# A change to a kernel

A Trainium2 kernel in Tile. Each change is traced through the code before it is run; then its result is given, and at the end why.

## The inputs

The reference program's inputs, by name, type and shape:

~~~text
x: float32 [8, 128, 512]
itok_B_2_6: int32 [8]
itok_B_3_7: int32 [8]
itok_Bx16_0_63: int32 [8, 16]
itok_B_207_1644: int32 [8]
itok_B_0_7: int32 [8]
L0_cond_W_gate: float32 [1376, 512]
L0_cond_W_up: float32 [1376, 512]
L0_cond_W_down: float32 [512, 1376]
L0_cond_A_gate: float32 [1, 16, 16, 512]
L0_cond_B_gate: float32 [1, 16, 1376, 16]
L0_cond_A_up: float32 [1, 16, 16, 512]
L0_cond_B_up: float32 [1, 16, 1376, 16]
L0_cond_A_down: float32 [1, 16, 16, 1376]
L0_cond_B_down: float32 [1, 16, 512, 16]
L0_ffn_base_W: float32 [512, 512]
L0_ffn_router_W: float32 [8, 512]
L0_ffn_lora_A: float32 [8, 512, 16]
L0_ffn_lora_B: float32 [8, 16, 512]
L1_cond_A: float32 [8, 512, 16]
L1_cond_B: float32 [8, 16, 512]
L1_ffn_A: float32 [8, 16, 512]
L1_ffn_B: float32 [8, 512, 16]
L1_ffn_Wr: float32 [8, 512]
L1_ffn_br: float32 [8]
L2_cond_Wq: float32 [4096, 512]
L2_cond_Wk: float32 [1024, 512]
L2_cond_Wv: float32 [1024, 512]
L2_cond_Wo: float32 [512, 4096]
L2_cond_q_norm_w: float32 [128]
L2_cond_k_norm_w: float32 [128]
L2_cond_k_cache: float32 [64, 32, 8, 128]
L2_cond_v_cache: float32 [64, 32, 8, 128]
L2_ffn_W: float32 [512, 512]
L2_ffn_b: float32 [512]
L2_ffn_A: float32 [512, 32]
L2_ffn_Bmat: float32 [32, 512]
L2_ffn_LiMEs: float32 [8, 32]
L3_cond_W: float32 [512, 512]
L3_cond_Wr: float32 [8, 512]
L3_cond_A: float32 [8, 16, 512]
L3_cond_B: float32 [8, 512, 16]
L3_ffn_A_w: float32 [512, 512]
L3_ffn_B_w: float32 [512, 512]
L3_ffn_Wq_w: float32 [16, 512]
L3_ffn_keys: float32 [64, 16]
~~~

## The kernel

This version passes the check below. Parts that the changes do not touch are left out, as marked.

~~~python
import itertools
import math
from contextlib import ExitStack
from types import SimpleNamespace
import concourse.bass as bass
import concourse.tile as tile
from concourse import bass_isa, mybir
from concourse._compat import with_exitstack
F32 = mybir.dt.float32
I32 = mybir.dt.int32
AF = mybir.ActivationFunctionType
ALU = mybir.AluOpType
AX = mybir.AxisListType
PSUM = bass.MemoryType.PSUM
P = 128
NB = 8
NT = NB * P
D = 512
DC = D // P
TG = NT // 512
FF = 1376
NF = (FF + P - 1) // P
HQ, HK, HD = 32, 8, 128
L = 512
LK = L + P
NQ = 8
GK = HK // NQ
REP = HQ // HK
# ... lines 29 to 33 left out
TWO_PI = 2.0 * math.pi
# ... lines 35 to 40 left out
def forward(ctx: ExitStack, tc: tile.TileContext, a: dict, out: bass.AP):
    nc = tc.nc
    pe, act, dve, pool, sp = nc.tensor, nc.scalar, nc.vector, nc.gpsimd, nc.sync
    def mm(o, lhsT, rhs, start, stop):
        pe.matmul(o, lhsT, rhs, start=start, stop=stop)
    const = ctx.enter_context(tc.tile_pool(name="const", bufs=1))
    xpool = ctx.enter_context(tc.tile_pool(name="xpool", bufs=1))
    ypool = ctx.enter_context(tc.tile_pool(name="ypool", bufs=1))
    c1 = ExitStack()
    ew = c1.enter_context(tc.tile_pool(name="ew", bufs=2, side="right"))
    ex = {"sm": c1.enter_context(tc.tile_pool(name="sm", bufs=2, side="right"))}
# ... lines 52 to 57 stand in the diff
    st = cg.enter_context(tc.tile_pool(name="st", bufs=2))
    def gate_weights(f, by=sp, parts=(slice(0, DC),)):
        fw = min(P, FF - f * P)
        fs = slice(f * P, f * P + fw)
        ws = [st.tile([P, DC, P], F32, tag="w" + n, name=f"w{n}_{f}") for n in "gu"]
        for cs in parts:
            for n, w in zip("gu", ws):
                by.dma_start(w[:, cs, :fw], a[f"W{n}T"].rearrange("(c p) o -> p c o", p=P)[:, cs, fs])
        return ws
    ids0_i = const.tile([P, NB], I32, tag="lora_ids_i", name="lora_ids_i")
    for c in range(DC):
        for t in (slice(0, 256), slice(256, 512)) if c == 0 else (slice(0, 512),):
            sp.dma_start(x[:, c, t], a["xT"][c * P : (c + 1) * P, t])
        if c == 0:
            first = gate_weights(0, act, (slice(0, 1), slice(1, 2), slice(2, DC)))
        if c == 1:
            sp.dma_start(ids0_i, a["lora_ids"].partition_broadcast(P))
    sp.dma_start(x[:, :, 512:NT], a["xT"].rearrange("(c p) t -> p c t", p=P)[:, :, 512:NT])
# ... lines 76 to 78 left out
    nought = w0.tile([P, NT // 4], F32, tag="tdm", name="nought")
    dve.memset(nought, 0.0)
    ramp = w0.tile([P, P], F32, tag="ramp", name="ramp")
# ... lines 82 to 89 left out
    within32 = w0.tile([P, 32], F32, tag="within32", name="within32")
# ... lines 91 to 103 left out
    ident = const.tile([P, P], F32, tag="ident", name="ident")
    block16 = const.tile([P, 8], F32, tag="block16", name="block16")
    dve.tensor_scalar(block16, eight, p_div16, None, ALU.is_equal)
    def ints(name, n, where=const):
# ... lines 108 to 113 left out
    def rows(name, n, where=const):
# ... lines 115 to 143 left out
    bias3 = const.tile([P, NB, 8], F32, tag="bias3", name="bias3")
# ... lines 145 to 171 left out
    def load_small(dst_pool, name, shape, src, tag=None, bufs=None):
# ... lines 173 to 176 left out
    def chunks(ap):
        return ap.rearrange("(c p) o -> p c o", p=P)
    HB = NB // TG
    def experts(tag, wmr, topk, mult, bias, wB, base, yT, evac, mid_of=None, width=136):
# ... lines 181 to 186 left out
        def mids(g, bank):
            m = sm.tile([P, HB, width], F32, tag="mid", name=f"mid_{tag}_{g}")
            for j in range(HB // 2):
                ps = bank([P, 2, width], f"midp_{tag}_{g}_{j}")
                for i in range(2):
                    t0 = (g * HB + 2 * j + i) * P
# ... lines 193 to 236 left out
        def mix(g, bank):
            pt = bank([P, HB, P], f"midTp_{tag}_{g}")
# ... lines 239 to 267 left out
    with c0:
        psp = c0.enter_context(tc.tile_pool(name="psp", bufs=8, space=PSUM))
# ... lines 270 to 276 left out
        idle = psp.tile([P, NT // 4], F32, tag="mm", name="idle")
        for _ in range(5):
            mm(idle, nought[:, 0:P], nought, True, True)
        Ag, Au = gathered("Ag", D), gathered("Au", D)
        Bg, Bu = gathered("Bg", FF), gathered("Bu", FF)
        Ad, Bd = gathered("Ad", FF), gathered("Bd", D)
# ... lines 283 to 287 left out
                ps = psp.tile([P, 4, P], F32, tag="mm", name=f"{name}_{q}")
# ... lines 289 to 297 left out
        def quarter(j):
            return slice(j * NT // 4, (j + 1) * NT // 4)
        def slot(j):
            return slice(j * 32, (j + 1) * 32)
        def mmq(o, lhsT, rhs, start, stop):
            pe.matmul(o, lhsT, rhs, start=start, stop=stop, skip_group_check=True)
        def bank(name):
            return psp.tile([P, 2, NT // 4], F32, tag="mm", name=name)
# ... lines 306 to 358 left out
        def gates_by_seven(f, A, meanwhile):
# ... lines 360 to 365 left out
            def new(name, g):
                return st.tile([P, NT // 4], F32, tag=f"{name}{g}", name=f"{name}_{f}_{g}", bufs=1)[:fw]
            B = []
            for g in range(TG):
                b11, _, b21, b22 = token_blocks(g)
                t1, t2, t3, t4 = (xs[:, g, k] for k in range(4))
                one, two, six = (bank(f"{n}_{f}_{g}")[:fw] for n in ("g1", "g2", "g6"))
# ... lines 373 to 413 left out
        NH = NF // 2
        wd = []
        def down_loaded():
            for k in range(2):
# ... lines 418 to 425 left out
                wd.append(t)
# ... lines 427 to 438 left out
        def h_sums(g, t, held=lambda: None):
            (b11, b12), (b21, b22) = (
                [h[:, NH * i : NH * (i + 1), quarter(2 * g + j)] for j in range(2)] for i in range(2)
# ... lines 442 to 445 left out
            held((b11, b21, b22, t1, t2, b12, t4))
            kept(dve.tensor_tensor(b12, b22, b12, ALU.subtract))
        kept = tc.keep_in_program_order
        with tc.issue_after(rows_known.ins):
            for g in range(TG):
                token_sums(g)
            A = weight_sums(1, second, dve)
        banks = gates(0, first, lora_in)
        lora_gates(0, banks)
        rot, angles, turn_angles = rotary(tc, rp, w0, lens, part, rows, kept)
        tabled = tables()
        for f in range(1, NF):
# ... lines 458 to 460 left out
            if f == 2:
                down_loaded()
            if f == NF // 2:
                AW = [down_weights(0, wop.tile([P, 3, NH, P], F32, tag="os", name="wds_0"))]
        cg.close()
# ... lines 466 to 471 stand in the diff
                mm(ps, wb1T[:, c, :], wmr1[:, c, :], c == 0, c == DC - 1)
            act.copy(w11, ps)
        tdm = w0.tile([P, NT // 4], F32, tag="tdm", name="tdm")
        def lora_down(AdT):
            ps = bank("td")
            for f in range(NF):
                fw = min(P, FF - f * P)
                for j in range(4):
                    mmq(ps[slot(j), 0, :], AdT[:fw, f, slot(j)], h[:fw, f, quarter(j)], f == 0, f == NF - 1)
            pair_masked(tdm, ps[:, 0, :])
        class Down:
            def __init__(self, g, k):
                self.g, self.k = g, k
                self.even, self.odd = (bank(f"dn_{g}_{k}_{j}") for j in range(2))
                self.p1, self.u = (
                    st.tile([P, NT // 4], F32, tag=n, name=f"{n}_dn_{g}_{k}") for n in ("dp", "du")
# ... lines 488 to 490 left out
            def into(self, o, l, r, start=False):
                for f in range(NH):
                    mmq(o, l[:, f, :], r[:, f, :], start and f == 0, False)
            def begin(self):
                a11, b11 = AW[self.k][0], HB_[self.g][0]
                self.into(self.even[:, 0], a11, b11, True)
                kept(act.copy(self.p1, self.even[:, 0]))
            def go_on(self):
# ... lines 499 to 511 left out
                for (i, j), ps in self.c.items():
                    mmq(ps, wd[self.k][:last, 2 * NH, i * P : (i + 1) * P],
                        h[:last, 2 * NH, quarter(2 * self.g + j)], False, False)
            def lora(self):
                for (i, j), ps in self.c.items():
                    o, q = 2 * self.k + i, 2 * self.g + j
                    mmq(ps, Bd[slot(q), o * P : (o + 1) * P], tdm[slot(q), :], False, True)
            def out(self):
                for (i, j), ps in self.c.items():
                    y = y0[:, 2 * self.k + i, quarter(2 * self.g + j)]
                    if (i, j) == (0, 0):
                        act.copy(y, ps)
# ... lines 524 to 526 left out
            return psp.tile(shape, F32, tag="mm", name=name)
        HB_ = []
        downs = [Down(0, k) for k in range(2)]
        def meanwhile(blocks):
            HB_.append(blocks)
            wT = transposed(wb1, D, "wb1T", tag="AgT")
            downs[0].begin()
            ranks_to_ranks(wT)
            AW.append(down_weights(1, st.tile([P, 3, NH, P], F32, tag="wds", name="wds_1", bufs=1)))
            AT = transposed(Ad, FF, "AdT", tag="Bg")
            downs[1].begin()
            lora_down(AT)
        h_sums(0, ypool.tile([P, 3, NH, NT // 4], F32, tag="y", name="hs_0"), meanwhile)
# ... lines 540 to 545 stand in the diff
        for d in downs:
            d.out()
        turn_angles()
        downs = [Down(1, k) for k in range(2)]
        downs[0].begin()
        downs[0].go_on()
        mids0, route0, mix0, outs0 = experts("l0", wmr0, "probs", 2.0, None, wB0, base0, y0, add_to_x)[:4]
# ... lines 553 to 560 left out
    ww = ctx.enter_context(tc.tile_pool(name="ww", bufs=1))
    psa = ExitStack()
    with psa:
        c2 = psa.enter_context(ExitStack())
        ps_ = psa.enter_context(tc.tile_pool(name="psa", bufs=2, space=PSUM, reuse_waits="tile"))
        sums = nc.dram_tensor("sums", (HQ * NB // REP, REP * P), F32, kind="Internal").ap()
        def small_bank(shape, name):
            return ps_.tile(shape, F32, tag="av", name=name)
        def large_bank(shape, name):
            return ps_.tile(shape, F32, tag="st", name=name, bufs=3)
        att = attention(tc, a, x, ident, lens, kvrow, part, ww, wop, ypool, sums, rot, eps, ps_, c2, chunks, mm)
        l1 = att.scratch([P, DC * P + NT], "l1")
        wa1 = l1[:, 0 : DC * P].rearrange("p (c r) -> p c r", c=DC)
        sp.dma_start(wa1, chunks(a["wa1"]))
        t1 = l1[:, DC * P : DC * P + NT]
        def adapt(g):
            tok = slice(g * 512, (g + 1) * 512)
# ... lines 578 to 581 left out
        mids1, route1, mix1, outs1 = experts(
            "l1", None, None, 16.0, br.unsqueeze(1).to_broadcast([P, NB, 8]), wB1, None, None, add_to_x,
# ... lines 584 to 597 left out
        att.begun(adapted)
# ... lines 599 to 603 left out
        att.first(lambda: mix1(1, small_bank), lambda *o: outs1(1, o, large_bank))
        kept = nc.dram_tensor("kept_x", (P, DC, NT), F32, kind="Internal").ap()
        c1.close()
        cl = ExitStack()
        late = cl.enter_context(tc.tile_pool(name="late", bufs=1, side="right"))
        def bank(tag, shape, name):
            return ps_.tile(shape, F32, tag=tag, name=name, bufs=2 if tag == "av" else 3)
        def room(tag, shape, name):
            return (ypool if tag == "y" else wop).tile(shape, F32, tag=tag, name=name)
        def end_of(in_order):
# ... lines 614 to 620 stand in the diff
        c3 = ExitStack()
        w3 = c3.enter_context(tc.tile_pool(name="w3", bufs=1, reuse_waits="tile"))
        ex["sm"] = c3.enter_context(tc.tile_pool(name="sm3", bufs=2, side="right", reuse_waits="tile"))
        end.open3(w3, ex["sm"])
        end.layer2(y2, bank, do=range(NB - 2, NB))
    redo_i = const.tile([P, 1], I32, tag="redo_i", name="redo_i")
    def sums_checked():
        odd, all_ = (w3.tile([P, HQ * NB], F32, tag=t, name=t) for t in ("odd", "all"))
        sp.dma_start(all_, sums.rearrange("n (a c) -> (n a) c", c=HQ * NB))
# ... lines 630 to 637 left out
    with c3:
        psp = c3.enter_context(tc.tile_pool(name="ps3", bufs=8, space=PSUM, reuse_waits="tile"))
        end.layer3(lambda tag, shape, name: psp.tile(shape, F32, tag="mm", name=name), sums_checked)
    cl.close()
    redo = nc.values_load(redo_i[0:1, 0:1], min_val=0, max_val=1)
    with tc.If(redo > 0):
        sp.dma_start(x, kept)
        y2 = attention_any(tc, a, x, ident, lens, kvrow, part, ww, wop, ypool, eps, rows, chunks, mm)
        with ExitStack() as c3:
            late = c3.enter_context(tc.tile_pool(name="late_a", bufs=1, side="right"))
            w3 = c3.enter_context(tc.tile_pool(name="w3_a", bufs=1))
            ex["sm"] = c3.enter_context(tc.tile_pool(name="sm3_a", bufs=2, side="right"))
            psp = c3.enter_context(tc.tile_pool(name="ps3_a", bufs=8, space=PSUM))
            def bank(tag, shape, name):
                return psp.tile(shape, F32, tag="mm", name=name)
# ... lines 653 to 659 stand in the diff
            end.load_w2()
            end.load_aw()
            end.shifted()
            end.open3(w3, ex["sm"])
            end.layer2(y2, bank)
            end.layer3(bank)
def attention(tc, a, x, ident, lens, kvrow, part, ww, wop, ypool, sums, rot, eps, psa, c2, chunks, mm):
    nc = tc.nc
    pe, act, dve, pool, sp = nc.tensor, nc.scalar, nc.vector, nc.gpsimd, nc.sync
    NC = LK // P
    NP = NB // 2
# ... lines 671 to 675 left out
    hide = ap.tile([P, NB, 4], F32, tag="hide", name="hide")
    dve.tensor_tensor(
        hide,
        kpos.unsqueeze(1).to_broadcast([P, NB, 4]),
        lens.unsqueeze(2).to_broadcast([P, NB, 4]),
# ... lines 681 to 684 left out
    for m in ("k", "q"):
        ws = ap.tile([P, NB, HD], F32, tag="ts" + m, name="ts" + m)
        wx = ap.tile([P, NB, HD], F32, tag="tx" + m, name="tx" + m)
        for dst, w, tr in ((ws, straight[m], "cos"), (wx, crossed[m], "sin")):
            for i in range(2):
                h = slice(i * 64, (i + 1) * 64)
                pool.tensor_tensor(
                    dst[:, :, h], w[:, h].unsqueeze(1).to_broadcast([P, NB, 64]), trig[tr], ALU.mult
# ... lines 693 to 697 left out
    for k in range(4):
        vals.append(ap.tile([P, NC, HD], F32, tag=f"vals{k}", name=f"vals{k}"))
    kvp = c2.enter_context(tc.tile_pool(name="kvp", bufs=2))
    wk = c2.enter_context(tc.tile_pool(name="wk", bufs=2))
    kc = a["k_cache"].rearrange("g s (q h) d -> (g s q) (h d)", q=NQ)
    vc = a["v_cache"].rearrange("g s (q h) d -> (g s q) (h d)", q=NQ)
    steps = [(qd, p) for qd in range(NQ) for p in range(NP)]
    S = {n: {} for n in range(len(steps))}
    turned, turned_new = (
        nc.dram_tensor("turned_" + name, (len(steps), 4, 32, 4, m, 32), F32, kind="Internal").ap()
        for name, m in (("cached", 8), ("new", 2 * REP + 2))
    )
    W, WO = {}, {}
    running = []
    def kept(i):
        return tc.keep_in_program_order(i) if running or i.ins.engine == pool.engine else i
# ... lines 714 to 728 left out
    def weights(qd):
        W[qd] = w = blocks(ww, "q", f"q7_{qd}", KW)
        at = 0
# ... lines 732 to 741 left out
        for _ in ops:
# ... lines 743 to 770 left out
    def tokens(n, tag="xs"):
# ... lines 772 to 777 left out
        if 0 < qd < NQ - 1:
            if not kept_sums:
                late.append(late[0].tile([P, NP, 4, 2, P], F32, tag="yT", name="xs_all"))
# ... lines 781 to 799 left out
        one = psa.tile([P, n], F32, tag="mm", name=f"{name}_one", bufs=3)
        p6, p5, fresh = two()
        six = psa.tile([P, n], F32, tag="mm", name=f"{name}_six", bufs=3)
# ... lines 803 to 827 left out
    def project(n, at={}):
# ... lines 829 to 840 left out
        def copied(ps):
            for to, here in places(0, 0):
                kept(act.copy(to, ps[:, here]))
        S[n].update(q=q, k=k, ssq=wk.tile([P, 2, REP + 1], F32, tag="ssq", name=f"ssq_{n}"))
        def two():
            p6 = psa.tile([P, KW], F32, tag="st", name=f"q_six_{n}", bufs=3)
            return p6, psa.tile([P, KW], F32, tag="mm", name=f"q_five_{n}", bufs=3), True
# ... lines 848 to 860 left out
        for v, here, to in (
            (s["q"][:, 1], slice(0, REP), s["ssq"][:, 1, 0:REP]), (s["k"][:, :, 0], slice(REP, REP + 2), s["ssq"][:, :, REP])
        ):
# ... lines 864 to 915 left out
    def written(dst, t, by=(sp,)):
        for q in range(4):
            kept(by[q % len(by)].dma_start(dst[:, :, q].rearrange("b i m d -> i b m d"), t[32 * q : 32 * q + 32]))
    def turn(n, by=(sp,)):
# ... lines 920 to 941 left out
    def fetch(n):
        s = S[n]
        m = 2 * REP
        src = turned_new[n].rearrange("b i a m d -> (b i) a m d")
# ... lines 946 to 948 left out
    def weigh(n, j, then={}):
        s = S[n]
        b = 2 * steps[n][1] + j
        s["pT", j] = pT = wk.tile([P, NC, REP, P], F32, tag="pT", name=f"pT_{n}_{j}")
        for c in range(NC):
            ps = psa.tile([P, REP * P], F32, tag="st", name=f"st_{n}_{j}_{c}", bufs=3)
# ... lines 955 to 967 left out
    def added(n, j):
        t, u = (wk.tile([P, REP * P], F32, tag=f"part{k}{j * (k == 0)}", name=f"part{k}_{n}_{j}", bufs=1) for k in range(2))
        c = [S[n]["pT", j][:, k, :, :].rearrange("p i t -> p (i t)") for k in range(NC)]
        S[n]["part", j] = t
        for o, l, r in ((t, c[0], c[1]), (u, c[2], c[3]), (t, t, u), (t, t, c[4])):
            kept(dve.tensor_tensor(o, l, r, ALU.add))
            yield
# ... lines 975 to 994 left out
    def mix(n, j):
        v, pT = vals[n % 2 * 2 + j], S[n]["pT", j]
        S[n]["av", j] = ps = psa.tile([P, REP * P], F32, tag="av", name=f"av_{n}_{j}")
# ... lines 998 to 1007 left out
            kept(dve.tensor_tensor(oT, S[n]["av", j], R, ALU.mult))
# ... lines 1009 to 1015 left out
    def leave(n, at={}):
        qd, p = steps[n]
        A = S[n]["oA"]
        y2 = Y[0]
# ... lines 1020 to 1030 left out
        def two():
            t = psa.tile([P, 2, HW], F32, tag="mm", name=f"wo_two_{n}", bufs=3)
# ... lines 1033 to 1037 left out
    Y = []
    def scratch(shape, name):
        return wk.tile(shape, F32, tag="pT", name=name)
# ... lines 1041 to 1047 left out
    def begun(behind):
# ... lines 1049 to 1051 left out
    def first(mixed, outs_):
# ... lines 1053 to 1063 left out
        def rest():
# ... lines 1065 to 1067 left out
            y2 = ypool.tile([P, NB, D], F32, tag="y", name="y2")
# ... lines 1069 to 1077 left out
    def run(pool_, end_of, bank, keep):
        late.append(pool_)
        y2 = Y[0]
# ... lines 1081 to 1088 left out
        end, prepared = None, iter(())
# ... lines 1090 to 1092 left out
        for n, (qd, p) in enumerate(steps):
# ... lines 1094 to 1107 left out
            if after:
# ... lines 1109 to 1119 left out
                leave(n - 1, {
# ... lines 1121 to 1123 left out
                    "c22": lambda: (every(wo_ops), keys_terms(), rotated(after), normed(after), turn(after)),
# ... lines 1125 to 1130 left out
            sums_of = added(n, 1)
            next(sums_of)
            summed(n, 0)
            if n == 0:
                next(sums_of)
# ... lines 1136 to 1140 left out
            if 0 < n < len(steps) - 2 and steps[n + 2][1] == 0:
                w_ops = W[steps[n + 2][0]].factors()
            inverted(n, some(w_ops))
            if n + 2 == len(steps):
                end.load_w2()
                end.load_aw()
            if left:
                end.shifted()
            if n == 0:
                every(tokens(2))
            if n == 5:
                prepared = end.prepare(bank, lambda shape, name: wk.tile(shape, F32, tag="xs", name=name, bufs=1))
            next(prepared, None)
            every(mix(n, 1))
            next(prepared, None)
# ... lines 1156 to 1158 left out
            if 0 < n < len(steps) - 2:
                turn_cached(n + 2)()
                some(w_ops)()
                every(tokens(n + 2))
            if n == 3:
                kept(keep())
            if n == 4:
                end = end_of(kept)
# ... lines 1167 to 1178 stand in the diff
def rotary(tc, rp, tp, lens, part, rows, kept):
    nc = tc.nc
    act, dve, pool = nc.scalar, nc.vector, nc.gpsimd
    freq = rows("inv_freq", 64, tp)
    norms = {n: rows(n + "_norm", HD, tp) for n in "qk"}
    shape = [P, NB, 64]
    pos = rp.tile([P, NB], F32, tag="pos", name="pos")
# ... lines 1186 to 1191 left out
    def steps():
        yield dve.tensor_scalar(pos, lens, part, None, ALU.add)
        yield dve.tensor_tensor(
            ang, pos.unsqueeze(2).to_broadcast(shape), freq.unsqueeze(1).to_broadcast(shape), ALU.mult
        )
        for name, turn in (("sin", 0.0), ("cos", 0.25)):
            k = tp.tile(shape, F32, tag="Au", name="k_" + name)
            r = red[name]
            yield dve.tensor_scalar(k, ang, 1.0 / TWO_PI, turn, ALU.mult, ALU.add)
            yield dve.tensor_scalar(k, k, ROUND, None, ALU.add)
            yield dve.tensor_scalar(k, k, ROUND, None, ALU.subtract)
            yield dve.scalar_tensor_tensor(r, k, -PI_A, ang, ALU.mult, ALU.add)
            yield dve.scalar_tensor_tensor(r, k, -PI_B, r, ALU.mult, ALU.add)
            yield dve.scalar_tensor_tensor(r, k, -PI_C, r, ALU.mult, ALU.add)
            if turn:
                yield dve.tensor_scalar(r, r, turn * TWO_PI, None, ALU.add)
            yield dve.tensor_scalar(r, r, PI_MAX, -PI_MAX, ALU.min, ALU.max)
        for n, scale in (("q", 1.0 / math.sqrt(HD)), ("k", 1.0)):
            w, wx = norms[n], crossed[n]
            yield dve.tensor_scalar(straight[n], w, scale, None, ALU.mult)
            yield dve.tensor_scalar(wx[:, 0:64], w[:, 64:128], -scale, None, ALU.mult)
            yield dve.tensor_scalar(wx[:, 64:128], w[:, 0:64], scale, None, ALU.mult)
# ... lines 1214 to 1216 left out
    return (trig, straight, crossed), steps(), last
def attention_any(tc, a, x, ident, lens, kvrow, part, ww, wop, ypool, eps, rows, chunks, mm):
    nc = tc.nc
    pe, act, dve, pool, sp = nc.tensor, nc.scalar, nc.vector, nc.gpsimd, nc.sync
    y2 = ypool.tile([P, NB, D], F32, tag="y", name="y2a")
    with ExitStack() as c2:
        rp = c2.enter_context(tc.tile_pool(name="rp", bufs=1))
        psa = c2.enter_context(tc.tile_pool(name="psa", bufs=2, space=PSUM))
        with tc.tile_pool(name="ra", bufs=1) as tp:
# ... lines 1226 to 1230 left out
        with tc.tile_pool(name="kpos_i", bufs=1) as tp:
# ... lines 1232 to 1236 left out
        wk = c2.enter_context(tc.tile_pool(name="wk", bufs=2))
# ... lines 1238 to 1255 left out
        W = {}
        def weights(qd):
            wkv = ww.tile([P, DC, 2 * GK * HD], F32, tag="qs", name=f"wkv_{qd}")
# ... lines 1259 to 1286 left out
        def project(qd, b):
# ... lines 1288 to 1311 left out
            ps = psa.tile([P, 512], F32, tag="mm", name=f"kv_{id_}")
# ... lines 1313 to 1317 left out
            qs = []
            for g in range(GK):
                ps = psa.tile([P, 512], F32, tag="mm", name=f"q_{id_}_{g}")
# ... lines 1321 to 1339 left out
            qs = [rope(t, "q", REP, tabs["q"], f"q_{id_}_{g}") for g, t in enumerate(qs)]
            return dict(id=id_, qs=qs, k=k2, kn=kn, vn=vn, kv=kv, mask=mask, nrs=nrs)
        def turn(s):
            id_ = s["id"]
            kT = wk.tile([P, GK, LK], F32, tag="kT", name=f"kT_{id_}")
            ps = psa.tile([P, GK, P], F32, tag="mm", name=f"kTn_{id_}")
# ... lines 1346 to 1350 left out
                ps = psa.tile([P, 512], F32, tag="mm", name=f"kTc_{id_}_{g}")
# ... lines 1352 to 1354 left out
                ps = psa.tile([P, 512], F32, tag="mm", name=f"qTp_{id_}_{g}")
# ... lines 1356 to 1367 left out
        def softmax(s, g, i, sc, pT, id_):
# ... lines 1369 to 1380 left out
            src = sc.rearrange("p (c t) -> p c t", t=P)
# ... lines 1382 to 1385 left out
        def mix(s, qd, b, g, pT, id_):
            ps = psa.tile([P, 512], F32, tag="mm", name=f"av_{id_}")
            nk = GK * HD
            for c in range(LK // P):
                v = s["vn"][:, c, g * HD : (g + 1) * HD] if c < 4 else s["kv"][:, nk + g * HD : nk + (g + 1) * HD]
                mm(ps, v, pT[:, c, :, :].rearrange("p i t -> p (i t)"), c == 0, c == LK // P - 1)
            oT = wk.tile([P, REP * P], F32, tag="oT", name=f"oT_{id_}", bufs=1)
            act.copy(oT, ps)
            ps = psa.tile([P, 512], F32, tag="mm", name=f"wo_{id_}")
            for i in range(REP):
                mm(ps, oT[:, i * P : (i + 1) * P], WO[qd][g][:, i, :], i == 0, i == REP - 1)
            if qd == 0 and g == 0:
                dve.tensor_copy(y2[:, b, :], ps)
            else:
                dve.tensor_tensor(y2[:, b, :], ps, y2[:, b, :], ALU.add)
        LAG = 2
        queue = []
        def drain(n):
            while len(queue) > n:
                s, qd, b, g, i, sc, pT = queue.pop(0)
                id_ = f"{qd}_{b}_{g}_{i}"
                softmax(s, g, i, sc, pT, id_)
                if i == REP - 1:
                    mix(s, qd, b, g, pT, id_)
        steps = [(qd, b) for qd in range(NQ) for b in range(NB)]
        WO = {}
        def prepare(n):
            qd, b = steps[n]
# ... lines 1414 to 1416 left out
        s = prepare(0)
        turn(s)
        for n, (qd, b) in enumerate(steps):
            more = n + 1 < len(steps)
            for g in range(GK):
                pT = wk.tile([P, LK // P, REP, P], F32, tag="pT", name=f"pT_{qd}_{b}_{g}", bufs=1)
                for i in range(REP):
                    sc = scores(s, g, i, f"{qd}_{b}_{g}_{i}")
                    queue.append((s, qd, b, g, i, sc, pT))
                    drain(LAG)
                    at = g * REP + i
                    if b == 0 and at == LAG:
                        WO[qd] = out_weights(qd)
                    if more and at == LAG:
                        later = prepare(n + 1)
                    if more and at == GQ - 2:
                        turn(later)
            if more:
                s = later
# ... lines 1436 to 1442 stand in the diff
    NE, NR = 64, 8
    NA = NT // 2 // P
    HB = NB // TG
    WR = 136 + NE
    def half(g):
        return slice(g * 512, (g + 1) * 512)
    def slot(j):
        return slice(j * 32, (j + 1) * 32)
    def mmq(o, lhsT, rhs, start, stop):
        return pe.matmul(o, lhsT, rhs, start=start, stop=stop, skip_group_check=True)
    def small(name, shape, src):
        t = early.tile(shape, F32, tag=name, name=name)
        kept(sp.dma_start(t, src))
        return t
    L3 = SimpleNamespace()
    Y2T = []
    A2 = small("A2", [P, DC, 32], chunks(a["A2"]))
# ... lines 1460 to 1478 stand in the diff
            kept(pe.matmul(ps[:, c, :], A2T[:, c * P : (c + 1) * P], LiT, start=True, stop=True))
        kept(act.copy(WH[:, :, 8:16], ps))
    W = {}
    def load_w2():
        W["2"] = tile_of_w2([P, DC, D], "WT2")
        kept(sp.dma_start(W["2"], chunks(a["W2T"])))
    def load_aw():
        W["a"] = tile_of_aw([P, DC, D], "AwT")
        kept(sp.dma_start(W["a"], chunks(a["AwT"])))
    def turn(y2, b, bank):
        if not Y2T:
            Y2T.append(early.tile([P, DC, NT], F32, tag="yT", name="y2T"))
        ps = bank("mm", [P, DC, P], f"y2T_{b}")
# ... lines 1492 to 1526 stand in the diff
        n8 = [P, NA, 8]
        def new(name, shape=n8):
            return sm.tile(shape, F32, tag="r_" + name, name=name + "2")
        big = new("big", [P, 2])
        for k in range(2):
            dve.tensor_reduce(
                big[:, k : k + 1], hd[:, :, 8 * k : 8 * k + 8], AX.XY, ALU.max, apply_absolute_value=True
# ... lines 1534 to 1539 left out
        dve.tensor_scalar(lg, hd[:, :, 0:8], top[:, 0:1], None, ALU.mult)
        dve.scalar_tensor_tensor(lg, hd[:, :, 8:16], top[:, 1:2], lg, ALU.mult, ALU.add)
        def over8(t):
            return t.unsqueeze(2).to_broadcast(n8)
        mx = new("mx", [P, NA])
# ... lines 1545 to 1548 left out
        s = new("s", [P, NA])
# ... lines 1550 to 1552 left out
        first = new("first")
        for i in range(NA):
            dve.max(first[:, i, :], p[:, i, :])
        m = new("m")
        dve.tensor_tensor(m, p, first[:, :, 1:2].to_broadcast(n8), ALU.subtract)
# ... lines 1558 to 1561 left out
        s2 = new("s2", [P, NA])
# ... lines 1563 to 1565 left out
        dve.tensor_tensor(p, p, over8(s2), ALU.mult)
        Z["p"] = p
    def gains(bank):
        p = Z["p"]
        pt = bank("mm", [P, NA, P], "pT2")
        for i in range(NA):
# ... lines 1572 to 1601 stand in the diff
            sp.dma_start(t, src)
            return t
        L3.w3 = w3
# ... lines 1605 to 1611 stand in the diff
            pool.memset(t, 0.0)
# ... lines 1613 to 1619 stand in the diff
        L3.steps = experts("l3", L3.wmr, "logits", 2.0, bias3, None, None, x, None, width=WR)
        L3.zgT = w3.tile([P, DC, NT], F32, tag="zgT", name="zgT")
    def copied(shape, name, ps, dst=None):
# ... lines 1623 to 1640 stand in the diff
            mmq(ps[slot(o), :], L3.wq[:, o, :], L3.W[:, o, :], True, True)
        qw = copied([P, D], "qw3", ps)
        ps = bank("mm", [P, P], "qbp")
        for o in range(DC):
            mmq(ps[slot(o), :], L3.wq[:, o, :], L3.wBT[:, o, :], True, True)
        qb = copied([P, P], "qb3", ps)
        yield
        ps = bank("mm", [P, DC, NE], "fkp")
        for d in range(DC):
            mm(ps[:, d, :], qw[:, d * P : (d + 1) * P], L3.keys, True, True)
        copied(None, None, ps, L3.wmr[:, :, 136:WR])
        ps = bank("mm", [P, NE], "gkp")
        mm(ps, qb, L3.keys, True, True)
        L3.GK = copied([P, NE], "gk3", ps)
# ... lines 1655 to 1671 left out
    class Seven:
        def __init__(self, name, bank, A, B):
            self.A, self.B = A, B
            self.even, self.odd = (bank("mm", [P, 2, 256], f"{name}_{i}") for i in range(2))
            self.p1, self.u = (
                L3.w3.tile([P, 256], F32, tag=f"seven_{n}", name=f"{n}_{name}", bufs=2) for n in ("p", "u")
# ... lines 1678 to 1680 left out
        def into(self, o, l, r, start=False):
            for c in range(2):
                mmq(o, l[:, c, :], r[:, c, :], start and c == 0, False)
# ... lines 1684 to 1699 left out
    S = {}
# ... lines 1701 to 1707 left out
        L3.F = L3.w3.tile([P, DC, D], F32, tag="F3", name="F3")
# ... lines 1709 to 1721 left out
        ps = bank("mm", [P, D], "gp")
        for o in range(DC):
            mm(ps, L3.wBT[:, o, :], W["a"][:, o, :], o == 0, o == DC - 1)
        L3.G = copied([P, D], "g3", ps)
    gates = {}
    def scores(g, bank):
        M, T = L3.steps[4:]
        w3 = L3.w3
        n64 = [P, HB, NE]
        ps = bank("mm", n64, f"sc3_{g}")
        for i in range(HB):
            mm(ps[:, i, :], T[g][:, i * P : (i + 1) * P], L3.GK, True, True)
        def new(name, shape=n64):
            return w3.tile(shape, F32, tag=name, name=f"{name}_{g}", bufs=2)
# ... lines 1736 to 1759 left out
    def ranks(g, bank):
        T = L3.steps[5]
        NG = NE // 2
        for k in range(HB // 2):
# ... lines 1764 to 1766 left out
            for i in range(2):
                b = 2 * k + i
                zg = L3.w3.tile([P, 512], F32, tag="zg", name=f"zg_{g}_{b}", bufs=4)
                for j in range(2):
                    ps, more = f.c[i, j]
                    part = slice(j * 256, (j + 1) * 256)
                    mmq(ps, T[g][:, b * P : (b + 1) * P], L3.G[:, part], False, True)
# ... lines 1774 to 1776 left out
                    dve.tensor_tensor(
                        zg[:, part].rearrange("p (e r) -> p e r", r=NR),
                        ps.rearrange("p (e r) -> p e r", r=NR),
                        gates[g][:, b, j * NG : (j + 1) * NG].unsqueeze(2).to_broadcast([P, NG, NR]),
                        ALU.mult,
                    )
                G3[g * HB + b] = zg
    def turned(g, bank):
        for i in range(HB):
            b = g * HB + i
            ps = bank("mm", [P, DC, P], f"zT3_{b}")
            for c in range(DC):
                pe.transpose(ps[:, c, :], G3[b][:, c * P : (c + 1) * P], ident)
            act.copy(L3.zgT[:, :, b * P : (b + 1) * P], ps)
# ... lines 1791 to 1795 left out
    def last(g, k):
        f = S["o", g, k]
        f.go_on()
        for (i, j), (ps, more) in reversed(f.c.items()):
            o = 2 * k + i
            tok = slice(g * 512 + j * 256, g * 512 + (j + 1) * 256)
            t = x[:, o, tok]
            if more is not None:
                dve.tensor_tensor(t, t, more, ALU.add)
        for ij in ((1, 1), (0, 1), (0, 0), (1, 0)):
            ps = f.c[ij][0]
            o = 2 * k + ij[0]
            tok = slice(g * 512 + ij[1] * 256, g * 512 + (ij[1] + 1) * 256)
# ... lines 1809 to 1841 stand in the diff
            return bank("mm", shape, name)
        weights_summed()
        mids(0, plain)
        route(0)
        fold_ranks(bank)
# ... lines 1847 to 1857 left out
        last_sums(0, tile_of_w2)
# ... lines 1859 to 1866 left out
        for k in range(2):
            last_begun(1, k, bank)
        last_sums(1, tile_of_aw)
        for k in range(2):
            S["o", 1, k].B = S["z", 1]
# ... lines 1872 to 1878 stand in the diff
    import numpy as np
    i = {k: np.asarray(v) for k, v in i.items()}
    h = {}
    h["xT"] = i["x"].reshape(NT, D).T
    for name, key in (
# ... lines 1884 to 1890 left out
    h["Ad"] = i["L0_cond_A_down"].reshape(256, FF)
    h["Bg"] = i["L0_cond_B_gate"][0].transpose(0, 2, 1).reshape(256, FF)
# ... lines 1893 to 1909 left out
    h["A2"], h["Bmat"] = i["L2_ffn_A"], i["L2_ffn_Bmat"]
    h["Li"], h["LiT"] = i["L2_ffn_LiMEs"], i["L2_ffn_LiMEs"].T
# ... lines 1912 to 1914 left out
    h["wB3"] = i["L3_cond_B"].transpose(0, 2, 1).reshape(128, D)
    h["base3"] = i["L3_cond_W"].T
# ... lines 1917 to 1933 left out
~~~

## The check

Each version is built for the chip and then run in the instruction-level simulator with its race detector on. The run must end, and the outputs must be finite and agree with the reference within bounds. A version can fail by a data race, a semaphore race, a deadlock, NaN or inf, wrong values, a read of memory that it has not written, or a refusal by the build. The simulator fills memory that was never written with NaN and refuses most reads of bytes that still belong to an earlier tile. Tile gives a tile its slot at its first write; tiles of one tag take their slots in the order in which the code first writes them, while other ready work may be reordered; a deadlock over slots is found when the kernel is built.

## Change 1, to the kernel above

~~~diff
--- before.py
+++ after.py
@@ -52,6 +52,19 @@
     wop = ctx.enter_context(tc.tile_pool(name="wop", bufs=1))
     rp = c1.enter_context(tc.tile_pool(name="rp", bufs=1, side="right"))
     x = xpool.tile([P, DC, NT], F32, tag="x", name="x")
+    w3T, wB3T, A2T = (
+        nc.dram_tensor(n, shape, F32, kind="Internal").ap()
+        for n, shape in (("w3_turned", (D, D)), ("wB3_turned", (D, P)), ("A2_turned", (32, D)))
+    )
+    late_weights = [
+        (a["base3"][d * P : (d + 1) * P, :], w3T[:, d * P : (d + 1) * P].rearrange("(b i) (q j) -> q i b j", i=32, j=32))
+        for d in range(DC)
+    ]
+    late_weights.append((a["wB3"], wB3T.rearrange("(b i) (q j) -> q i b j", i=32, j=32)))
+    late_weights.append((
+        a["A2"].rearrange("(c p) r -> p c r", p=P), A2T.rearrange("i (c q j) -> q i c j", q=4, j=32)
+    ))
+    late_turned = w3T, wB3T, A2T
     c0 = ExitStack()
     w0 = c0.enter_context(tc.tile_pool(name="w0", bufs=1))
     cg = ExitStack()
@@ -466,6 +479,15 @@
         st = c0.enter_context(tc.tile_pool(name="st2", bufs=2, reuse_waits="tile"))
         wb1 = load_small(w0, "wb1", [P, D], a["wb1"], tag="Au")
         w11 = const.tile([P, 136], F32, tag="w11", name="w11")
+        def weights_turned():
+            for n, (src, dst) in enumerate(late_weights):
+                t = w0.tile([P, 2, D], F32, tag=("Ad", "Bg")[n % 2], name=f"late_{n}")
+                m = math.prod(src.shape[1:])
+                first = t[:, 0, :m] if len(src.shape) == 2 else t[:, 0, :m].rearrange("p (c j) -> p c j", j=src.shape[2])
+                kept(sp.dma_start(first, src))
+                kept(dve.transpose(t[:, 1, :m], t[:, 0, :m]))
+                for q in range(4):
+                    kept(sp.dma_start(dst[q], t[32 * q : 32 * q + 32, 1, :m].rearrange("i (b j) -> i b j", j=32)))
         def ranks_to_ranks(wb1T):
             ps = psp.tile([P, 136], F32, tag="mm", name="w11p")
             for c in range(DC):
@@ -540,6 +562,7 @@
         for d in downs:
             d.go_on()
         h_sums(1, st.tile([P, 3, NH, NT // 4], F32, tag="hs", name="hs_1", bufs=1), HB_.append)
+        weights_turned()
         y0 = ypool.tile([P, DC, NT], F32, tag="y", name="y0")
         for d in downs:
             d.lora()
@@ -614,7 +637,7 @@
             return ending(
                 tc, a, out, x, ident, bias3, experts, late,
                 lambda shape, name: ww.tile(shape, F32, tag="q7", name=name),
-                lambda shape, name: ww.tile(shape, F32, tag="qs", name=name), room, chunks, mm, in_order,
+                lambda shape, name: ww.tile(shape, F32, tag="qs", name=name), room, chunks, mm, late_turned, in_order,
             )
         y2, end = att.run(late, end_of, bank, lambda: sp.dma_start(kept, x))
         c2.close()
@@ -653,7 +676,7 @@
             end = ending(
                 tc, a, out, x, ident, bias3, experts, late,
                 lambda shape, name: ww.tile(shape, F32, tag="q7", name=name),
-                lambda shape, name: ww.tile(shape, F32, tag="qs", name=name), room, chunks, mm,
+                lambda shape, name: ww.tile(shape, F32, tag="qs", name=name), room, chunks, mm, late_turned,
             )
             for _ in end.prepare(bank, lambda shape, name: late.tile(shape, F32, tag="oT", name=name)):
                 pass
@@ -1167,12 +1190,9 @@
             if qd == NQ - 1 and p:
                 for j in range(2):
                     end.turn(y2, 2 * (p - 1) + j, bank)
-            if n + 2 == len(steps):
-                end.low(0, bank)
-                end.anchors(0, bank)
         divided(n)
         every(outputs(n))
-        end.product(0, "st", bank)
+        end.product(0, ("st", "st"), bank)
         leave(n)
         return y2, end
     return SimpleNamespace(begin=begin, begun=begun, first=first, run=run, scratch=scratch)
@@ -1436,7 +1456,7 @@
         drain(0)
     return y2
 def ending(
-    tc, a, out, x, ident, bias3, experts, early, tile_of_w2, tile_of_aw, room, chunks, mm, kept=lambda i: i
+    tc, a, out, x, ident, bias3, experts, early, tile_of_w2, tile_of_aw, room, chunks, mm, late_turned, kept=lambda i: i
 ):
     nc = tc.nc
     pe, act, dve, pool, sp = nc.tensor, nc.scalar, nc.vector, nc.gpsimd, nc.sync
@@ -1460,19 +1480,17 @@
     LiT = small("LiT", [32, 8], a["LiT"])
     Li = small("Li", [8, 32], a["Li"])
     bcol = small("bcol", [P, DC], a["b2c"])
-    WH = early.tile([P, DC, 16], F32, tag="WH", name="WH")
+    WH = early.tile([P, DC, 32], F32, tag="WH", name="WH")
+    kept(pool.memset(WH[:, :, 16:32], 0.0))
     kept(sp.dma_start(WH[:, :, 0:8], chunks(a["W2T"])[:, :, 0:8]))
     b16 = early.tile([P, 16], F32, tag="b16", name="b16")
     kept(pool.memset(b16, 0.0))
     kept(sp.dma_start(b16[:, 0:8], a["b8"].partition_broadcast(P)))
-    zq = early.tile([P, TG, P], F32, tag="zq", name="zq")
+    zq = early.tile([P, NT // 4], F32, tag="zq", name="zq")
     hd = early.tile([P, NA, 16], F32, tag="hd", name="hd")
     def prepare(bank, room):
-        pt = bank("mm", [P, D], "A2Tp")
-        for c in range(DC):
-            kept(pe.transpose(pt[:32, c * P : (c + 1) * P], A2[:, c, :], ident))
         A2T = room([32, D], "A2T")
-        kept(act.copy(A2T, pt[:32]))
+        kept(sp.dma_start(A2T, late_turned[2]))
         yield
         ps = bank("mm", [P, DC, 8], "alp")
         for c in range(DC):
@@ -1492,35 +1510,39 @@
         for c in range(DC):
             pe.transpose(ps[:, c, :], y2[:, b, c * P : (c + 1) * P], ident)
         (act.copy if b % 2 else dve.tensor_copy)(Y2T[0][:, :, b * P : (b + 1) * P], ps)
-    def low(g, bank):
-        ps = bank("mm", [P, P], f"z2_{g}")
+    def quarter(q):
+        return slice(q * NT // 4, (q + 1) * NT // 4)
+    def low(bank):
+        ps = bank("mm", [P, NT // 4], "z2")
         for c in range(DC):
-            for j in range(HB):
-                b = g * HB + j
-                mmq(ps[slot(j), :], A2[:, c, :], Y2T[0][:, c, b * P : (b + 1) * P], c == 0, c == DC - 1)
-        dve.tensor_copy(zq[:, g, :], ps)
-    def anchors(g, bank):
-        ps = bank("mm", [P, 2, 16], f"hd_{g}")
-        for i in range(2):
-            t0 = (2 * g + i) * 2 * P
-            for c in range(DC):
-                mm(ps[:, i, :], Y2T[0][:, c, t0 + 1 : t0 + 2 * P : 2], WH[:, c, :], c == 0, c == DC - 1)
-        dve.tensor_tensor(
-            hd[:, 2 * g : 2 * g + 2, :], ps, b16.unsqueeze(1).to_broadcast([P, 2, 16]), ALU.add
-        )
+            for q in range(4):
+                mmq(ps[slot(q), :], A2[:, c, :], Y2T[0][:, c, quarter(q)], c == 0, c == DC - 1)
+        act.copy(zq, ps)
+    def anchors(bank, meanwhile):
+        ps = bank("mm", [P, P], "hdT")
+        for c in range(DC):
+            for q in range(4):
+                mmq(ps[slot(q), :], WH[:, c, :], Y2T[0][:, c, q * NT // 4 + 1 : (q + 1) * NT // 4 : 2], c == 0, c == DC - 1)
+        hdT = L3.w3.tile([P, P], F32, tag="hdT", name="hdTs")
+        dve.tensor_copy(hdT, ps)
+        meanwhile()
+        ps = bank("mm", [P, NA, 32], "hd")
+        pe.transpose(ps.rearrange("p q e -> p (q e)"), hdT, ident)
+        dve.tensor_tensor(hd, ps[:, :, 0:16], b16.unsqueeze(1).to_broadcast([P, NA, 16]), ALU.add)
     H = {}
     def shifted():
         for c in range(DC):
             kept(act.activation(x[:, c, :], x[:, c, :], AF.Identity, bias=bcol[:, c : c + 1]))
-    def product(b, tag, bank):
-        ps = bank(tag, [P, DC, P], f"h_{b}")
-        for o in range(DC):
-            for c in range(DC):
-                mmq(
-                    ps[:, o, :], W["2"][:, c, o * P : (o + 1) * P], Y2T[0][:, c, b * P : (b + 1) * P],
-                    o == 0 and c == 0, False,
-                )
-        H[b] = ps
+    def product(q, tags, bank, at=range(2), begun=False):
+        for i, tag in zip(at, tags):
+            ps = H[q, i] if begun else bank(tag, [P, 2, NT // 4], f"h_{q}_{i}")
+            for o in range(2):
+                for c in range(DC):
+                    mmq(
+                        ps[:, o, :], W["2"][:, c, (2 * i + o) * P : (2 * i + o + 1) * P], Y2T[0][:, c, quarter(q)],
+                        not begun and o == 0 and c == 0, begun and c == DC - 1,
+                    )
+            H[q, i] = ps
     sm = early
     Z = {}
     def routing():
@@ -1572,30 +1594,32 @@
             pe.transpose(pt[:8, i, :], p[:, i, :], ident)
         pT = L3.w3.tile([8, NA * P], F32, tag="pT", name="pTs2")
         act.copy(pT, pt[:8].rearrange("p i t -> p (i t)"))
-        pm = bank("mm", [P, TG, 64], "pmix")
-        for g in range(TG):
-            for j in range(HB):
-                b = g * HB + j
-                mmq(pm[slot(j), g, :], Li, pT[:, b * 64 : (b + 1) * 64], g == 0, True)
-        zp = L3.w3.tile([P, TG, P], F32, tag="zp", name="zp")
+        pm = bank("mm", [P, P], "pmix")
+        for q in range(4):
+            mmq(pm[slot(q), :], Li, pT[:, q * P : (q + 1) * P], q == 0, True)
+        zp = L3.w3.tile([P, NT // 4], F32, tag="zp", name="zp")
         dve.scalar_tensor_tensor(
-            zp.rearrange("p g (t two) -> p g t two", two=2),
-            zq.rearrange("p g (t two) -> p g t two", two=2),
+            zp.rearrange("p (t two) -> p t two", two=2),
+            zq.rearrange("p (t two) -> p t two", two=2),
             0.5,
-            pm.unsqueeze(3).to_broadcast([P, TG, 64, 2]),
+            pm.unsqueeze(2).to_broadcast([P, P, 2]),
             ALU.mult,
             ALU.mult,
         )
         Z["zp"] = zp
-    def delta(g):
+    def delta(tags, bank):
         zp, Bm = Z["zp"], L3.Bm
-        for o in range(DC):
-            for j in range(HB):
-                mmq(H[g * HB + j][:, o, :], Bm[slot(j), o * P : (o + 1) * P], zp[slot(j), g, :], False, True)
-        for j in range(HB):
-            b = g * HB + j
-            t = x[:, :, b * P : (b + 1) * P]
-            dve.tensor_tensor(t, H[b], t, ALU.add)
+        for i, tag in enumerate(tags):
+            H[3, i] = bank(tag, [P, 2, NT // 4], f"h_3_{i}")
+        for i in range(2):
+            for o in range(2):
+                for q in range(4):
+                    at = (2 * i + o) * P
+                    mmq(H[q, i][:, o, :], Bm[slot(q), at : at + P], zp[slot(q), :], q == 3 and o == 0, q < 3)
+    def added(q):
+        for i in range(2):
+            t = x[:, 2 * i : 2 * i + 2, quarter(q)]
+            dve.tensor_tensor(t, H[q, i], t, ALU.add)
     def open3(w3, ex_sm):
         def load(name, shape, src):
             t = w3.tile(shape, F32, tag=name, name=name)
@@ -1605,7 +1629,7 @@
         L3.Bm = w3.tile([P, D], F32, tag="Bm", name="Bm2")
         for j in range(4):
             sp.dma_start(L3.Bm[slot(j), :], a["Bmat"])
-        L3.base = load("base3", [P, DC, D], chunks(a["base3"]))
+        L3.W = load("W3", [P, DC, D], chunks(late_turned[0]))
         L3.wq = w3.tile([P, DC, 32], F32, tag="Wq3", name="Wq3")
         L3.keys = w3.tile([P, NE], F32, tag="keys4", name="keys4")
         for t in (L3.wq, L3.keys):
@@ -1613,7 +1637,7 @@
         sp.dma_start(L3.wq[:, :, 0:16], chunks(a["Wq3"]))
         for j in range(4):
             sp.dma_start(L3.keys[32 * j : 32 * j + 16, :], a["keysT"])
-        L3.wB = load("wB3", [P, D], a["wB3"])
+        L3.wBT = load("wB3T", [P, DC, P], chunks(late_turned[1]))
         L3.wmr = w3.tile([P, DC, WR], F32, tag="wmr3", name="wmr3")
         sp.dma_start(L3.wmr[:, :, 0:136], chunks(a["wmr3"]))
         L3.Bw = load("BwT", [P, DC, D], chunks(a["BwT"]))
@@ -1623,18 +1647,6 @@
         t = L3.w3.tile(shape, F32, tag=name, name=name) if dst is None else dst
         act.copy(t, ps)
         return t
-    def weights_turned(bank):
-        L3.W = L3.w3.tile([P, DC, D], F32, tag="W3", name="W3")
-        for o in range(DC):
-            ps = bank("mm", [P, DC, P], f"W3p_{o}")
-            for d in range(DC):
-                pe.transpose(ps[:, d, :], L3.base[:, d, o * P : (o + 1) * P], ident)
-            copied(None, None, ps.rearrange("p c d -> p (c d)"), L3.W[:, o, :])
-            yield
-        ps = bank("mm", [P, DC, P], "wB3p")
-        for o in range(DC):
-            pe.transpose(ps[:, o, :], L3.wB[:, o * P : (o + 1) * P], ident)
-        L3.wBT = copied([P, DC, P], "wB3T", ps)
     def fold_scores(bank):
         ps = bank("mm", [P, D], "qwp")
         for o in range(DC):
@@ -1809,33 +1821,27 @@
             t = x[:, o, tok]
             dve.tensor_tensor(t, ps, t, ALU.add)
             sp.dma_start(out[o * P : (o + 1) * P, tok], t)
-    def layer2(y2, bank, held=lambda: None, do=range(NB)):
+    def layer2(y2, bank, do=range(NB)):
         for b in do:
             turn(y2, b, bank)
-        for g in range(TG):
-            if g or len(do) > HB:
-                low(g, bank)
-                anchors(g, bank)
+        anchors(bank, lambda: low(bank))
         where = ["mm"]
-        def free(tag, shape, name):
-            return bank(where[0], shape, name)
-        turning, folding = weights_turned(free), fold_scores(free)
-        for b in range(HB):
-            if b not in H:
-                product(b, "av" if b == HB - 1 else "st", bank)
-                next(turning, None)
+        folding = fold_scores(lambda tag, shape, name: bank(where[0], shape, name))
+        if (0, 0) not in H:
+            product(0, ("st", "st"), bank)
+        product(1, ("st", "av"), bank)
         routing()
+        product(2, ("av",), bank)
+        next(folding)
         gains(bank)
-        product(HB, "av", bank)
-        next(turning, None)
-        delta(0)
+        product(2, ("mm",), bank, range(1, 2))
+        delta(("mm", "mm"), bank)
+        for q in range(3):
+            added(q)
+        product(3, ("mm", "mm"), bank, begun=True)
+        added(3)
         where[0] = "st"
-        for b in range(HB + 1, NB):
-            product(b, "mm", bank)
-            for _ in turning:
-                pass
-            next(folding, None)
-        delta(1)
+        next(folding, None)
     def layer3(bank, between=lambda: None):
         mids, route, mix = L3.steps[:3]
         def plain(shape, name):
@@ -1872,7 +1878,7 @@
         last(1, 0)
         last(1, 1)
     return SimpleNamespace(
-        prepare=prepare, load_w2=load_w2, load_aw=load_aw, turn=turn, low=low, anchors=anchors,
+        prepare=prepare, load_w2=load_w2, load_aw=load_aw, turn=turn,
         product=product, shifted=shifted, open3=open3, layer2=layer2, layer3=layer3,
     )
 def arrays_of(i):
~~~

### Trace

1. The diff, in order.
   - Three Internal DRAM tensors, `w3_turned` (512,512), `wB3_turned` (512,128), `A2_turned` (32,512), and a list of six (source, destination) pairs.
   - `weights_turned` in `forward`: `w0` tags "Ad" and "Bg", SP loads, `dve.transpose`, SP stores. It is called after the second `h_sums`.
   - `late_turned` is passed to both `ending` calls.
   - `run`: the early `low` and `anchors` go; `product(0, ("st", "st"), bank)` takes two banks.
   - `ending`: `WH` is 32 wide with a memset, `zq` is [P,256], `A2T` comes from DRAM.
   - `low`, `anchors`, `product`, `gains`, `delta` and `added` work by quarters of 256 tokens.
   - `open3` loads `L3.W` and `L3.wBT` already turned; the PE version is removed. `layer2` has a new order.

2. Are the turned weights right? For d=0 the source is `base3[0:128, :]`, m=512. The 32x32 block transpose gives t[32q+i, 32b+j] = base3[32q+j, 32b+i]. `dst[q]` is w3T[32b+i, 32q+j], b to 15, so w3T is base3 transposed. d=3 adds 384 to the column. The removed PE code gave W[p, o, dP+r] = base3[dP+r, oP+p], and `chunks(w3T)` gives the same. `wB3` follows the same indices. For `A2`, n=5, m=4*32=128, and A2T[i, 128c+32q+j] = A2[128c+32q+j, i]. All three layouts agree. The DVE block form of the transpose is what the Trainium skill's page on VectorE describes.

3. Can the staging tiles collide? `late_0` takes "Ad" at its load, after the transposes that read `Ad` in `meanwhile`. `late_1` takes "Bg", last held by `AdT`, which `lora_down(AT)` reads earlier in the code. Each late tile is 2*512*4 = 4096 bytes, below 1376*4 = 5504 of `Ad` and 11*128*4 = 5632 of `AdT`. `late_2` waits for the four stores of `late_0`, which precede it on SP and depend only on its load and DVE transpose. No cycle forms. DRAM reads come from tracked tensors, as with `kept_x`. The local name `first` does not touch the outer one, and `kept` is rebound to a DRAM tensor only after the call.

4. `prepare`: `A2T` is written by the DMA from `late_turned[2]` before the matmul with `A2T[:, c * P ...]`. `WH` columns 0:8 come from DMA, 8:16 from `act.copy`, 16:32 from the pool memset into SBUF. Every column is written before `anchors`.

5. `product(0)` in `run` needs tokens 0..255, blocks 0 and 1. The turns for p=1..3 give blocks 0..5, so its data is there. It holds two of three "st" banks while `leave(n)` runs. The printed parts of `leave` use "mm" with three buffers; the rest of its lines are left out.

6. `anchors`: for each c and q, output `ps[slot(q), :]` is [32,128] and the moving operand runs from 256q+1 by 2, 128 columns. Start at c==0 is given for every q, so each quadrant is cleared. The transpose gives ps[t, 32q+e], viewed [P,4,32], and columns 0:16 equal the old `hd`. `L3.w3` exists because `open3` precedes `layer2` in both paths. `low` also starts every q at c==0; `act.copy(zq, ps)` has shape [P,256].

7. Do banks suffice in `layer2`? H(0,0) and H(0,1) take st, H(1,0) the third st, H(1,1) av, H(2,0) the second av. `zip(range(2), ("av",))` runs i=0 only. Before H(2,1), the "mm" tiles `qwp`, `qbp`, `pT2` and `pmix` are each freed by their own copy or by `zp`. H(2,1), H(3,0), H(3,1) then take the three mm banks. The total is 8, and `delta` needs no further one. It closes without a deadlock.

8. Do the written-bits in H hold? For q<3, `product` starts only at o==0, c==0; o==1 finds clear bits and overwrites, then `delta` adds with start False. For q==3, `delta` starts at o==0 over 128 columns of the array, hence all four quadrants; o==1 overwrites; `product(3, begun=True)` adds. Different row tiles q go to different H banks. This closes.

9. Does `pmix` follow the same rule? The new line is `mmq(pm[slot(q), :], Li, pT[:, q * P : (q + 1) * P], q == 0, True)`. At q=0 the output is partitions 0..31 with start True: the bits of that bank in quadrant 0 clear. At q=1 the output is partitions 32..63 with start False, and likewise q=2 and q=3 at 64..95 and 96..127. The old line started at `g == 0` for each of the four j, so each quadrant was cleared once. The Trainium skill's page on PSUM states that a first matmul clears the bank only on the quadrants it writes, and that a later one without it adds where a bit is set. Quadrants 1 to 3 therefore keep what earlier tenants left.

10. What did they leave? The "mm" slots earlier held the y2T transposes, `hdT`, `z2`, `qwp`, `qbp` and `pT2`. `z2`, `qwp` and `qbp` write columns 0..127 in all four quadrants, leaving bits set; `hdT` does the same. `pT2` writes `pt[:8]`, quadrant 0 only, so an earlier tenant's bits in quadrants 1 to 3 survive it. Whichever of the three slots `pmix` gets, columns 0..127 of quadrants 1..3 have bits set. The result there is the mix plus old finite data, for example a `qbp` or `z2` value.

11. What reads it? `zp` multiplies 0.5*`zq` by `pm`, so slots 1..3 of `zp` are wrong. `delta` puts slot q into H[q, i], and `added` puts that into `x` for tokens 256..1023. Layer 3 and `out` take this up. The sum is formed by PE writes to the tile's own bank, so no DVE read touches bytes that `pmix` did not write. Stale contents are finite, so NaN is not expected.

12. `zp` shape: `pm.unsqueeze(2)` broadcast to [P,128,2] matches [P,(128 two)]; one PSUM input only. `w3` loses `base3` and `wB3` and gains 512 bytes, so space shrinks. `fold_scores` runs to its yield and later completes in "st" banks freed by `added`.

13. Forecast: the turned weights, slots and H accumulation hold. The missing start on quadrants 1 to 3 of `pmix` is met on every schedule and corrupts three quarters of the layer 2 delta with finite values. A refusal of the accumulation as a read of an earlier tile's bytes is the lesser possibility.

Verdict before the run: it gives wrong values (chance of passing: 6 in 100).

### Result

The version read memory that it had not written, or went out of bounds.

~~~text
RuntimeError: Attempt to read data for psum tensor pmix_10293 (id: 747) accessed memory that's potentially conflicting with
  - qwp_10272 (line 633, id: 744)
~~~

## Trying a fix

Step 9 found it. `pmix_10293` (id 747) is the tile that lacks a start for q of 1 to 3; `qwp_10272` (line 633, id 744) is an earlier "mm" tenant from step 10. The refused read is the accumulation itself. Each quadrant needs its own start.

~~~diff
--- before.py
+++ after.py
@@ -1597,5 +1597,5 @@
         pm = bank("mm", [P, P], "pmix")
         for q in range(4):
-            mmq(pm[slot(q), :], Li, pT[:, q * P : (q + 1) * P], q == 0, True)
+            mmq(pm[slot(q), :], Li, pT[:, q * P : (q + 1) * P], True, True)
         zp = L3.w3.tile([P, NT // 4], F32, tag="zp", name="zp")
         dve.scalar_tensor_tensor(
~~~

The four outputs lie in four different quadrants, each written once, so a start on each clears only its own bits and overwrites all 128 columns. No tile, bank or byte is added. The start in `delta` at q == 3 and o == 0 covers all 128 partitions and needs no such change. The remaining risk is a fault later in `delta` or layer 3, which the refusal may have hidden; their printed layouts and bank counts agree. Chance of passing: 88 in 100.

The patched version passed the check.

The run confirms that separate starts close the fault and that no second fault hid behind it in this check; the patched version was not run on a chip. The patch cures the fault: each slot of `pmix` receives one product, which now overwrites. It adds no wait and gives up no part of the change. The printed code shows no other place to mend.

## Why change 1 failed

By the Trainium skill's PSUM page, a start clears written-bits only in the quadrants its matmul writes, and a matmul without start adds wherever a bit is set. Before the change, `g == 0` held once for each j, so each quadrant had its own start, and the second g went to other columns, whose bits were clear. A chip would be harmed too: the same page says that a group whose first matmul lacks a start adds onto what an earlier matmul left wherever the bit is set, and that the chip does not guard these rules. That is not run.

The trace in hindsight. Steps 9 and 10 reached the right line and mechanism. The verdict was wrong in the class of failure. Step 11 said "The sum is formed by PE writes to the tile's own bank, so no DVE read touches bytes that `pmix` did not write". That is true of the DVE, but it left out that an accumulating matmul itself counts as a read here. The check "refuses most reads of bytes that still belong to an earlier tile", this one among them, so the run stops before `zp` is formed. Step 13 named that outcome but ranked it below wrong values, although it is met first.

Step 10 left the tenant open among several, whereas the message names one. Step 8 holds: the 128 columns of the array are those of `at : at + P`, which become the output's 128 partitions and so cover four quadrants.

To carry over. When several matmuls write different 32-partition slots of one PSUM tile, check that the first matmul into each slot's quadrant carries a start, its own or one that spans several quadrants, unless the region was set to zero first and no matmul there carries a start. In this simulator, a missing one in a reused slot whose bits are still set was met as a read of the earlier tile's bytes before any wrong value appeared.
